# A change to a kernel

A Trainium2 kernel in raw Bass. Each change is traced through the code before it is run; then its result is given, and at the end why.

## The inputs

The reference program's inputs, by name, type and shape:

~~~text
x: float32 [8, 256, 512]
cond_2048: float32 [8, 512]
L0_cond_W_emb: float32 [512, 1024]
L0_cond_b_emb: float32 [1024]
L0_cond_g_norm: float32 [512]
L0_cond_W_qkv: float32 [512, 1536]
L0_cond_g_q: float32 [32]
L0_cond_g_k: float32 [32]
L0_cond_W_out: float32 [512, 512]
L0_ffn_kernel: float32 [512, 512]
L0_ffn_bias: float32 [512]
L1_cond_W_ih: float32 [512, 1536]
L1_cond_W_hh: float32 [512, 1536]
L1_cond_b_ih: float32 [1536]
L1_cond_b_hh: float32 [1536]
L1_ffn_router_weight: float32 [64, 512]
L1_ffn_e_bias: float32 [64]
L1_ffn_w_gate: float32 [64, 512, 176]
L1_ffn_w_up: float32 [64, 512, 176]
L1_ffn_w_down: float32 [64, 176, 512]
L1_ffn_sh_gate: float32 [512, 176]
L1_ffn_sh_up: float32 [512, 176]
L1_ffn_sh_down: float32 [176, 512]
~~~

## The kernel

This version passes the check below. Parts that the changes do not touch are left out, as marked.

~~~python
from contextlib import ExitStack
import concourse.bass as bass
from concourse import mybir
P = 128
F32 = mybir.dt.float32
BF16 = mybir.dt.bfloat16
I32 = mybir.dt.int32
U32 = mybir.dt.uint32
ALU = mybir.AluOpType
ACT = mybir.ActivationFunctionType
AX = mybir.AxisListType
B, T, D = 8, 256, 512
N = B * T
KC = D // P
NT = N // P
TB = T // P
HEADS = 16
DH = D // HEADS
HPC = P // DH
# ... lines 20 to 29 left out
QMAX = 127.0
MAGIC = 12582912.0
# ... lines 32 to 34 left out
class Chain:
    def __init__(self, eng, sem, base=0):
        self.eng, self.sem, self.base, self.n = eng, sem, base, 0
    def __call__(self, ins):
        self.n += 1
        ins.then_inc(self.sem, 1)
        self.eng.wait_ge(self.sem, self.base + self.n)
PRIME = 1
PRIME_DMA = 16
class Kernel:
# ... lines 45 to 49 left out
    def build(self):
        with ExitStack() as ctx:
            nc = self.nc
            self.x = ctx.enter_context(nc.sbuf_tensor("x", [P, NT, D], F32))
            self.ident = ctx.enter_context(nc.sbuf_tensor("ident", [P, P], F32))
            self.ones = ctx.enter_context(nc.sbuf_tensor("ones", [P, P], F32))
            self.bank = [ctx.enter_context(nc.psum_tensor(f"bank{i}", [P, 512], F32)) for i in range(8)]
            self.xT = ctx.enter_context(nc.sbuf_tensor("xT", [P, KC, N], F32))
            with ExitStack() as c0:
                self.layer0(c0)
            with ExitStack() as c1:
                self.gru(c1)
            with ExitStack() as c2:
                self.router(c2)
            with ExitStack() as c3:
                self.experts(c3)
    def layer0(self, ctx):
        nc, io, x, ident, ones, bank, xT = self.nc, self.io, self.x, self.ident, self.ones, self.bank, self.xT
        def sb(name, shape, dt=F32):
            return ctx.enter_context(nc.sbuf_tensor(name, shape, dt))
# ... lines 70 to 76 stand in the diff
        biasrow = sb("biasrow", [P, D])
        modG = sb("modG", [P, KC, B])
        modS = sb("modS", [P, KC, B])
        kq = sb("kq", [P, KC, D], BF16)
        krow = sb("krow", [P, D])
        rin = sb("rin", [P, NT])
        epsc = sb("epsc", [P, 1])
        setup = ExitStack()
        def tmp_sb(name, shape, dt=F32):
            return setup.enter_context(nc.sbuf_tensor(name, shape, dt))
        wemb = tmp_sb("wemb", [P, KC, 2 * D])
        condT = tmp_sb("condT", [P, KC, B])
# ... lines 89 to 102 left out
        ld_x, ld_w, ld_k = [sem(f"ld_x{i}") for i in range(NT // 4)], sem("ld_w"), sem("ld_k")
        c_id, c_ready = sem("c_id"), sem("c_ready")
        emb_done, mod_chain, ss_act, ss_done, rms_done = (
            sem("emb_done"), sem("mod_chain"), sem("ss_act"), sem("ss_done"), sem("rms_done"))
        krow_done, diag_ready = sem("krow_done"), sem("diag_ready")
        with nc.Block() as block:
            @block.sync
            def _(sp):
# ... lines 111 to 115 left out
                sp.dma_start(wqkv[:], io["W_qkv"].rearrange("(k p) n -> p k n", p=P)).then_inc(ld_k, 16)
            @block.scalar
            def _(act):
                act.dma_start(bembc[:], io["b_emb"]).then_inc(ld_w, 16)
                act.dma_start(gnc[:], io["g_norm"]).then_inc(ld_w, 16)
                for r in range(HPC):
                    act.dma_start(gcol[DH * r:DH * r + DH, 0:1], io["g_q"]).then_inc(ld_w, 16)
                    act.dma_start(gcol[DH * r:DH * r + DH, 1:2], io["g_k"]).then_inc(ld_w, 16)
                act.dma_start(kern[:], io["kernel"].rearrange("(k p) n -> p k n", p=P)).then_inc(ld_k, 16)
                act.dma_start(kernT[:], io["kernelT"].rearrange("(k p) n -> p k n", p=P)).then_inc(ld_k, 16)
                act.dma_start(wout[:], io["W_out"].rearrange("(k p) n -> p k n", p=P)).then_inc(ld_k, 16)
                act.dma_start(biasrow[:], io["ffn_bias"].partition_broadcast(P)).then_inc(ld_k, 16)
                for t in range(1, NT, 2):
# ... lines 129 to 131 left out
                    nc.scalar.activation(sqa[:], x[:, t, :], ACT.Square, accum_out=ssq[:, t:t + 1]
                                         ).then_inc(ss_act, 1)
                act.wait_ge(ss_act, NT // 2)
                act.wait_ge(ss_done, NT // 2)
                act.wait_ge(c_ready, 1)
                nc.scalar.activation(rms[:], ssq[:], ACT.Sqrt, bias=epsc[:], scale=1.0 / D).then_inc(rms_done, 1)
            @block.gpsimd
            def _(pool):
                nc.gpsimd.memset(ident[:], 0.0).then_inc(c_id, 1)
                nc.gpsimd.memset(identb[:], 0.0).then_inc(c_id, 1)
                pool.wait_ge(c_id, 2)
                for m in (ident, identb):
# ... lines 144 to 156 stand in the diff
                for k in range(KC):
                    nc.vector.tensor_scalar(modG[:, k, :], emb[:, k, :], bembc[:, k:k + 1], 1.0, ALU.add, ALU.add)
                    last = nc.vector.tensor_scalar(modS[:, k, :], emb[:, KC + k, :], bembc[:, KC + k:KC + k + 1],
                                                   None, ALU.add)
                step(last)
                for k in range(KC):
                    nc.vector.tensor_scalar(modG[:, k, :], modG[:, k, :], gnc[:, k:k + 1], None, ALU.mult)
                nc.vector.tensor_scalar(gcol[:, 0:1], gcol[:, 0:1], float(DH) ** -0.5, None, ALU.mult)
                for t in range(0, NT, 2):
                    dve.wait_ge(ld_x[t // 4], 16)
                    if t:
                        dve.wait_ge(ss_done, t // 2)
                    nc.vector.tensor_tensor_reduce(sqd[:], x[:, t, :], x[:, t, :], 1.0, 0.0, ALU.mult, ALU.add,
# ... lines 170 to 176 left out
                for k in range(KC):
                    if k:
                        dve.wait_ge(krow_done, k)
                    nc.vector.tensor_scalar(diag[:], ident[:], kcol[:, k:k + 1], None, ALU.mult).then_inc(diag_ready, 1)
# ... lines 181 to 187 left out
                am, z, inv = bqs[:, 0:1], bqs[:, 1:2], bqs[:, 2:3]
# ... lines 189 to 202 left out
            def _(pe):
                pe.wait_ge(ld_w, 16 * (4 + 2 * HPC))
                for m in range(2 * KC):
                    for k in range(KC):
                        last = nc.tensor.matmul(bank[0][:, m * B:(m + 1) * B], wemb[:, k, m * P:(m + 1) * P],
                                                condT[:, k, :], start=(k == 0), stop=(k == KC - 1))
                last.then_inc(emb_done, 1)
                pe.wait_ge(c_ready, 1)
                for k in range(KC):
                    pe.wait_ge(diag_ready, k + 1)
                    nc.tensor.matmul(bank[1][:, k * P:(k + 1) * P], ones[:], diag[:], start=True, stop=True
                                     ).then_inc(krow_done, 1)
# ... lines 215 to 482 stand in the diff
        def sb(name, shape, dt=F32):
            return ctx.enter_context(nc.sbuf_tensor(name, shape, dt))
        def sem(name):
            return ctx.enter_context(nc.semaphore("g_" + name))
        gi = sb("gi", [P, 2, TC, NG * GB])
        wih = sb("wih", [P, KC, NG * D])
        whh = sb("whh", [P, KC, NG * D])
        bic = sb("bic", [P, NG * KC])
        bhc = sb("bhc", [P, NG * KC])
        bhn = sb("bhn", [P, KC, B])
# ... lines 493 to 502 left out
        ld = sem("ld")
        bias_ready, gi_done, gi_kept = sem("bias_ready"), sem("gi_done"), sem("gi_kept")
        h_ready, rn_done, z_done, rn_kept, z_kept = (
            sem("h_ready"), sem("rn_done"), sem("z_done"), sem("rn_kept"), sem("z_kept"))
        r_folded, n_folded, z_folded = sem("r_folded"), sem("n_folded"), sem("z_folded")
        r_ready, n_ready, z_ready, t1_ready, t2_ready, dh_ready, zd_ready, h_kept = (
            sem("r_ready"), sem("n_ready"), sem("z_ready"), sem("t1_ready"), sem("t2_ready"), sem("dh_ready"),
            sem("zd_ready"), sem("h_kept"))
# ... lines 511 to 520 left out
        with nc.Block() as block:
            @block.sync
            def _(sp):
                sp.dma_start(bic[:], io["b_ih"]).then_inc(ld, 16)
                sp.dma_start(bhc[:], io["b_hh"]).then_inc(ld, 16)
                sp.dma_start(hT[:, :, 0:B], io["condT"].rearrange("(k p) b -> p k b", p=P)).then_inc(ld, 16)
# ... lines 527 to 529 left out
            def _(pe):
# ... lines 531 to 600 left out
            def _(act):
                with act.Fori(0, NCH) as c:
                    for s in range(TC):
# ... lines 604 to 608 left out
                        nc.scalar.activation(rg[:], FR[:, 0:GB], ACT.Tanh, scale=0.5).then_inc(r_ready, 1)
                        act.wait_ge(z_done, t + 1)
                        nc.scalar.copy(gh[:, 2, :], ZB[:, 0:P]).then_inc(z_kept, 1)
# ... lines 612 to 614 left out
                        nc.scalar.activation(zg[:], FZ[s % 2][:, 0:GB], ACT.Tanh, scale=0.5).then_inc(z_ready, 1)
            @block.vector
            def _(dve):
                dve.wait_ge(ld, 80)
                nc.vector.memset(hT[:, :, B:32], 0.0).then_inc(h_ready, 1)
# ... lines 620 to 626 left out
                def keep_input(n, p, g):
                    dve.wait_ge(gi_done, n + 1)
                    nc.vector.tensor_tensor(
# ... lines 630 to 632 left out
                        ALU.add).then_inc(gi_kept, 1)
                def chunk(c, p, final):
                    dve.wait_ge(gi_kept, (c + 1) * NG)
                    for s in range(TC):
# ... lines 637 to 641 left out
                        nc.vector.scalar_tensor_tensor(out=t1[:], in0=rg[:], scalar=1.0, in1=FN[:, 0:GB],
                                                       op0=ALU.add, op1=ALU.mult).then_inc(t1_ready, 1)
# ... lines 644 to 665 left out
            def _(pool):
# ... lines 667 to 671 left out
    def router(self, ctx):
        nc, io, x, ident, ones, bank, hT = self.nc, self.io, self.x, self.ident, self.ones, self.bank, self.xT
        def sb(name, shape, dt=F32):
            return ctx.enter_context(nc.sbuf_tensor(name, shape, dt))
        def sem(name):
            return ctx.enter_context(nc.semaphore("r_" + name))
# ... lines 678 to 681 left out
        before = sb("before", [P, P], BF16)
        onesb = sb("onesb", [P, P], BF16)
# ... lines 684 to 689 left out
        rows = sb("rows", [P, D])
# ... lines 691 to 731 left out
        with nc.Block() as block:
            @block.sync
            def _(sp):
# ... lines 735 to 752 left out
            def _(pool):
# ... lines 754 to 781 left out
            def _(pe):
# ... lines 783 to 809 left out
            def _(act):
# ... lines 811 to 821 left out
            def _(dve):
# ... lines 823 to 884 left out
    def experts(self, ctx):
        nc, io, ident, bank = self.nc, self.io, self.ident, self.bank
        def sb(name, shape, dt=F32):
            return ctx.enter_context(nc.sbuf_tensor(name, shape, dt))
        def sem(name):
            return ctx.enter_context(nc.semaphore("e_" + name))
# ... lines 891 to 909 left out
        xT_done, xT_ready, gu_done, sig_ready, gs_ready, ah_ready, ahT_done, ahT_ready, y_done, y_ready = (
            sem("xT_done"), sem("xT_ready"), sem("gu_done"), sem("sig_ready"), sem("gs_ready"), sem("ah_ready"),
# ... lines 912 to 918 left out
        with nc.Block() as block:
            @block.sync
            def _(sp):
# ... lines 922 to 937 left out
            def _(pool):
# ... lines 939 to 973 left out
            def _(pe):
# ... lines 975 to 1019 left out
            def _(act):
# ... lines 1021 to 1042 left out
            def _(dve):
# ... lines 1044 to 1084 left out
def program(nc, shapes):
    io = {n: nc.dram_tensor("in_" + n, s, dt, kind="ExternalInput").ap() for n, (s, dt) in shapes.items()}
# ... lines 1087 to 1097 left out
~~~

## The check

Each version is built for the chip and then run in the instruction-level simulator with its race detector on. The run must end, and the outputs must be finite and agree with the reference within bounds. A version can fail by a data race, a semaphore race, a deadlock, NaN or inf, wrong values, a read of memory that it has not written, or a refusal by the build. The simulator fills memory that was never written with NaN and refuses most reads of bytes that still belong to an earlier tile. The race detector takes semaphore waits and drains, with what follows from them, as order. Queue order serves between TensorE's matmuls and transposes, except in the row-tile case below; on another engine it does not order a compute instruction's write after an earlier compute instruction's read, whatever the distance. It also counts as data races, when nothing orders them, two engines on one PSUM bank and 32-partition quadrant, reads included; two matmuls from different row tiles of one tiling mode into one bank and quadrant; and two Pool instructions in which different Q7 cores both read or both write the same 16 partitions, the cores being counted from each operand's start partition. A wait on an engine's compute instruction covers its earlier compute instructions. Most reads of SBUF or PSUM bytes last written under another tensor's name are refused, padding included.

## Change 1, to the kernel above

~~~diff
--- before.py
+++ after.py
@@ -70,7 +70,7 @@
         def sem(name):
             return ctx.enter_context(nc.semaphore("a_" + name))
         identb = sb("identb", [P, P], BF16)
-        headmean = sb("headmean", [P, P])
+        onesb = sb("onesb", [P, P], BF16)
         gcol = sb("gcol", [P, 2])
         wqkv = sb("wqkv", [P, KC, 3 * D])
         wout = sb("wout", [P, KC, D])
@@ -144,13 +144,11 @@
                     nc.gpsimd.affine_select(out=m[:], in_=m[:], compare_op=ALU.not_equal, fill=1.0, base=0,
                                             pattern=[[-1, P]], channel_multiplier=1)
                 nc.gpsimd.memset(ones[:], 1.0)
+                nc.gpsimd.memset(onesb[:], 1.0)
                 nc.gpsimd.memset(epsc[:], RMS_EPS).then_inc(c_ready, 1)
             @block.vector
             def _(dve):
                 step = Chain(dve, mod_chain)
-                step(nc.vector.memset(headmean[:], 0.0))
-                for r in range(HPC):
-                    nc.vector.memset(headmean[DH * r:DH * r + DH, DH * r:DH * r + DH], 1.0 / DH)
                 dve.wait_ge(ld_w, 16 * (4 + 2 * HPC))
                 dve.wait_ge(emb_done, 1)
                 emb = bank[0][:, 0:2 * KC * B].rearrange("p (m b) -> p m b", b=B)
@@ -215,268 +213,379 @@
         setup.close()
         xr = sb("xr", [P, TB, D])
         xnT = sb("xnT", [P, KC, T])
-        sq = sb("sq", [P, 2, T])
-        rs = sb("rs", [P, 2, T])
-        ri = sb("ri", [P, 2, T])
-        qk = sb("qk", [P, 2 * KC, T])
-        v = sb("v", [P, TB, D])
-        nmax = sb("nmax", [P, KC, HPC * TB])
-        esum = sb("esum", [P, KC, HPC * TB])
-        erec = sb("erec", [P, KC, HPC * TB])
-        prob = sb("prob", [P, 2, HPC, TB, T])
-        probT = sb("probT", [P, HPC, TB, T])
+        sq = sb("sq", [P, TB, 2 * D])
+        ss = sb("ss", [P, TB, 2 * HEADS])
+        rt = sb("rt", [P, TB, 2 * HEADS])
+        ri = sb("ri", [P, TB, 2 * HEADS])
+        qkn = sb("qkn", [P, TB, 2 * D])
+        qT = sb("qT", [P, KC, T])
+        kT = sb("kT", [P, KC, T])
+        v = sb("v", [P, TB, HEADS, DH + 1])
+        nmax = sb("nmax", [P, KC, TB, HPC])
+        nmb = sb("nmb", [P, TB, KC, P], BF16)
+        nmT = sb("nmT", [P, KC, T], BF16)
+        pT = sb("pT", [P, HPC, TB, T])
+        orc = sb("orc", [P, KC, TB, HPC])
+        o = sb("o", [P, TB, D])
         oT = sb("oT", [P, KC, T])
         yq = sb("yq", [P, TB, D])
         ys = sb("ys", [P, TB, 8])
         qn = sb("qn", [P, TB, D], BF16)
-        qT = sb("qT", [P, TB, KC, P], BF16)
+        qnT = sb("qnT", [P, TB, KC, P], BF16)
         zt = sb("zt", [P, TB, D])
         x1s = sb("x1s", [P, TB, D])
-        G, S, PVB = bank[0:2], bank[2:6], bank[6]
-        XB = [bank[7][:, :].bitcast(BF16), bank[6][:, :].bitcast(BF16)]
-        xr_ready, xT_done, xn_ready = sem("xr_ready"), sem("xT_done"), sem("xn_ready")
-        qk_done, sq_ready, ms_done, rs_ready, ri_ready, qk_ready = (
-            sem("qk_done"), sem("sq_ready"), sem("ms_done"), sem("rs_ready"), sem("ri_ready"), sem("qk_ready"))
-        v_done, v_ready = sem("v_done"), sem("v_ready")
-        sc_done, max_ready, exp_ready, rec_ready, prob_ready = (
-            sem("sc_done"), sem("max_ready"), sem("exp_ready"), sem("rec_ready"), sem("prob_ready"))
-        pT_done, pT_ready, pv_done, oT_ready = sem("pT_done"), sem("pT_ready"), sem("pv_done"), sem("oT_ready")
-        y_done, yc, q_ready, qT_done, qT_ready, acc_done, x1_ready, x1T_done, x1T_ready, x1_kept = (
-            sem("y_done"), sem("yc"), sem("q_ready"), sem("qT_done"), sem("qT_ready"), sem("acc_done"),
+        G, S, A = bank[0:2], bank[2:6], bank[6:8]
+        GB16 = [g[:].bitcast(BF16) for g in G]
+        NMB = A[0][:].bitcast(BF16)
+        xr_ready, xT_done, xn_act, xn_dve = sem("xr_ready"), sem("xT_done"), sem("xn_act"), sem("xn_dve")
+        qk_done, sq_ready, ss_ready, rt_ready, ri_ready, qkn_ready = (
+            sem("qk_done"), sem("sq_ready"), sem("ss_ready"), sem("rt_ready"), sem("ri_ready"), sem("qkn_ready"))
+        v_ones, v_done, v_ready = sem("v_ones"), sem("v_done"), sem("v_ready")
+        qT_done, qT_ready, kT_done, kT_ready = sem("qT_done"), sem("qT_ready"), sem("kT_done"), sem("kT_ready")
+        s_done, max_ready, hi_ready, nm_ready, nmT_done, nmT_ready = (
+            sem("s_done"), sem("max_ready"), sem("hi_ready"), sem("nm_ready"), sem("nmT_done"), sem("nmT_ready"))
+        st_done, exp_ready, pv_done, orc_ready, o_ready, oT_done, oT_ready = (
+            sem("st_done"), sem("exp_ready"), sem("pv_done"), sem("orc_ready"), sem("o_ready"), sem("oT_done"),
+            sem("oT_ready"))
+        y_done, yc, q_ready, qnT_done, qnT_ready, acc_done, x1_ready, x1T_done, x1T_ready, x1_kept = (
+            sem("y_done"), sem("yc"), sem("q_ready"), sem("qnT_done"), sem("qnT_ready"), sem("acc_done"),
             sem("x1_ready"), sem("x1T_done"), sem("x1T_ready"), sem("x1_kept"))
-        M2 = 2 * KC
-        NP_ = KC * HPC
-        YSTEPS = 30
+        YSTEPS = 24
         with nc.Block() as block:
             @block.tensor
             def _(pe):
-                with pe.Fori(0, B) as b:
-                    pe.wait_ge(x1T_ready, PRIME + b * TB)
+                def project(f, h):
+                    if h == 0:
+                        pe.wait_ge(oT_ready, f * 2 + 2)
+                    for k in range(KC):
+                        last = nc.tensor.matmul(G[h][:], oT[:, k, h * P:(h + 1) * P], wout[:, k, :],
+                                                start=(k == 0), stop=(k == KC - 1))
+                    last.then_inc(y_done, 1)
+                def turn_quantised(f, h):
+                    pe.wait_ge(q_ready, f * TB + h + 1)
+                    for k in range(KC):
+                        last = nc.tensor.transpose(GB16[h][:, k * P:(k + 1) * P], qn[:, h, k * P:(k + 1) * P], identb[:])
+                    last.then_inc(qnT_done, 1)
+                def feed(f, h):
+                    pe.wait_ge(qnT_ready, f * TB + h + 1)
+                    for k in range(KC):
+                        last = nc.tensor.matmul(G[h][:], qnT[:, h, k, :], kq[:, k, :],
+                                                start=(k == 0), stop=(k == KC - 1))
+                    last.then_inc(acc_done, 1)
+                def turn_x1(f, h):
+                    pe.wait_ge(x1_ready, f * TB + h + 1)
+                    for k in range(KC):
+                        last = nc.tensor.transpose(G[h][:, k * P:(k + 1) * P], x1s[:, h, k * P:(k + 1) * P], ident[:])
+                    last.then_inc(x1T_done, 1)
+                def scores(b, m):
+                    if m % 2 == 0:
+                        pe.wait_ge(qT_ready, b * 2 + m // 2 + 1)
+                        pe.wait_ge(kT_ready, b * 2 + m // 2 + 1)
+                    for r in range(HPC):
+                        if m:
+                            pe.wait_ge(max_ready, b * HEADS + (m - 1) * HPC + r + 1)
+                        rows = slice(DH * r, DH * r + DH)
+                        for h in range(TB):
+                            last = nc.tensor.matmul(S[r][:, h * T:(h + 1) * T], qT[rows, m, h * P:(h + 1) * P],
+                                                    kT[rows, m, :], start=True, stop=True)
+                        last.then_inc(s_done, 1)
+                def turn_max(b, m):
+                    pe.wait_ge(nm_ready, b * KC + m + 1)
+                    if m:
+                        pe.wait_ge(nmT_ready, b * KC + m)
                     for h in range(TB):
-                        pe.wait_ge(xr_ready, b * TB + h + 1)
-                        for k in range(KC):
-                            last = nc.tensor.transpose(G[h][:, k * P:(k + 1) * P], xr[:, h, k * P:(k + 1) * P], ident[:])
+                        last = nc.tensor.transpose(NMB[:, (m % 2) * T + h * P:(m % 2) * T + (h + 1) * P],
+                                                   nmb[:, h, m, :], identb[:])
+                    last.then_inc(nmT_done, 1)
+                def scores_t(b, n):
+                    m, r = n // HPC, n % HPC
+                    if r == 0:
+                        pe.wait_ge(nmT_ready, b * KC + m + 1)
+                    if m == 0:
+                        pe.wait_ge(max_ready, b * HEADS + (KC - 1) * HPC + r + 1)
+                    else:
+                        pe.wait_ge(exp_ready, b * HEADS + n - HPC + 1)
+                    rows = slice(DH * r, DH * r + DH)
+                    for kt in range(TB):
+                        nc.tensor.matmul(S[r][:, kt * T:(kt + 1) * T], kT[rows, m, kt * P:(kt + 1) * P],
+                                         qT[rows, m, :], start=True, stop=False)
+                        last = nc.tensor.matmul(S[r][:, kt * T:(kt + 1) * T], onesb[rows, :], nmT[rows, m, :],
+                                                start=False, stop=True)
+                    last.then_inc(st_done, 1)
+                def values(b, n):
+                    m, r = n // HPC, n % HPC
+                    pe.wait_ge(exp_ready, b * HEADS + n + 1)
+                    if r == 0 and m == 1:
+                        pe.wait_ge(nmT_ready, b * KC + KC)
+                    if r == 0 and m >= 2:
+                        pe.wait_ge(o_ready, b * KC + m - 1)
+                    for h in range(TB):
+                        c = (h * HPC + r) * (DH + 1)
+                        for kt in range(TB):
+                            last = nc.tensor.matmul(A[(m + 1) % 2][:, c:c + DH + 1], pT[:, r, kt, h * P:(h + 1) * P],
+                                                    v[:, kt, n, :], start=(kt == 0), stop=(kt == TB - 1))
+                    last.then_inc(pv_done, 1)
+                def turn(b, f):
+                    if f is not None:
+                        pe.wait_ge(x1T_ready, PRIME + f * TB)
+                    pe.wait_ge(xr_ready, b * TB + TB)
+                    for g in range(2):
+                        for k in (2 * g, 2 * g + 1):
+                            for h in range(TB):
+                                last = nc.tensor.transpose(G[g][:, (k % 2) * T + h * P:(k % 2) * T + (h + 1) * P],
+                                                           xr[:, h, k * P:(k + 1) * P], ident[:])
                         last.then_inc(xT_done, 1)
-                    pe.wait_ge(xn_ready, b * TB + TB)
-                    def head_ms(m):
-                        pe.wait_ge(sq_ready, b * M2 + m + 1)
-                        if m >= 2:
-                            pe.wait_ge(rs_ready, b * M2 + m - 1)
-                        nc.tensor.matmul(S[m % 2][:, 0:T], headmean[:], sq[:, m % 2, :], start=True, stop=True
-                                         ).then_inc(ms_done, 1)
-                    for m in range(M2):
-                        if m >= 2:
-                            pe.wait_ge(qk_ready, b * M2 + m - 1)
-                        for k in range(KC):
-                            last = nc.tensor.matmul(G[m % 2][:, 0:T], wqkv[:, k, m * P:(m + 1) * P], xnT[:, k, :],
-                                                    start=(k == 0), stop=(k == KC - 1))
+                    pe.wait_ge(xn_act, b + 1)
+                    pe.wait_ge(xn_dve, b + 1)
+                    for h in range(TB):
+                        for s in range(2):
+                            for k in range(KC):
+                                last = nc.tensor.matmul(S[2 * h + s][:], xnT[:, k, h * P:(h + 1) * P],
+                                                        wqkv[:, k, s * D:(s + 1) * D],
+                                                        start=(k == 0), stop=(k == KC - 1))
                         last.then_inc(qk_done, 1)
-                        if m:
-                            head_ms(m - 1)
+                    if f is not None:
+                        pe.wait_ge(oT_ready, f * 2 + 2)
                     for h in range(TB):
                         for k in range(KC):
-                            last = nc.tensor.matmul(S[2 + h][:], xnT[:, k, h * P:(h + 1) * P], wqkv[:, k, 2 * D:3 * D],
+                            last = nc.tensor.matmul(A[h][:], xnT[:, k, h * P:(h + 1) * P], wqkv[:, k, 2 * D:3 * D],
                                                     start=(k == 0), stop=(k == KC - 1))
                         last.then_inc(v_done, 1)
-                        if h == 0:
-                            head_ms(M2 - 1)
-                    def scores(m):
-                        if m == 0:
-                            pe.wait_ge(qk_ready, b * M2 + M2)
-                            pe.wait_ge(v_ready, b * TB + TB)
-                        for q in range(TB):
-                            for r in range(HPC):
-                                if q == 0 and m:
-                                    pe.wait_ge(exp_ready, b * NP_ * TB + (m - 1) * HPC * TB + r * TB + TB)
-                                rows = slice(DH * r, DH * r + DH)
-                                last = nc.tensor.matmul(S[r][:, q * T:(q + 1) * T], qk[rows, m, q * P:(q + 1) * P],
-                                                        qk[rows, KC + m, :], start=True, stop=True)
-                                if q == TB - 1:
-                                    last.then_inc(sc_done, 1)
-                    scores(0)
-                    for m in range(KC):
-                        if m + 1 < KC:
-                            scores(m + 1)
-                        for r in range(HPC):
-                            n = m * HPC + r
-                            pe.wait_ge(prob_ready, b * NP_ + n + 1)
-                            if n >= 2:
-                                pe.wait_ge(pT_ready, b * NP_ + n - 1)
-                            for kt in range(TB):
-                                for q in range(TB):
-                                    c = kt * T + q * P
-                                    last = nc.tensor.transpose(G[r % 2][:, c:c + P],
-                                                               prob[:, m % 2, r, q, kt * P:(kt + 1) * P], ident[:])
-                            last.then_inc(pT_done, 1)
-                        pe.wait_ge(pT_ready, b * NP_ + (m + 1) * HPC)
-                        if m:
-                            pe.wait_ge(oT_ready, b * KC + m)
-                        for kt in range(TB):
-                            for r in range(HPC):
-                                hd = (m * HPC + r) * DH
-                                last = nc.tensor.matmul(PVB[DH * r:DH * r + DH, (m % 2) * T:(m % 2 + 1) * T],
-                                                        v[:, kt, hd:hd + DH], probT[:, r, kt, :],
-                                                        start=(kt == 0), stop=(kt == TB - 1))
-                        last.then_inc(pv_done, 1)
-                    pe.wait_ge(oT_ready, b * KC + KC)
+                    pe.wait_ge(qkn_ready, b * TB + TB)
+                    for g in range(2):
+                        for s, (dst, done) in enumerate(((G[g], qT_done), (A[g], kT_done))):
+                            if s:
+                                pe.wait_ge(v_ready, b * TB + g + 1)
+                            for m in (2 * g, 2 * g + 1):
+                                for h in range(TB):
+                                    c = (m % 2) * T + h * P
+                                    last = nc.tensor.transpose(dst[:, c:c + P],
+                                                               qkn[:, h, s * D + m * P:s * D + (m + 1) * P], ident[:])
+                            last.then_inc(done, 1)
+                    scores(b, 0)
+                    scores(b, 1)
+                    if f is not None:
+                        project(f, 0)
+                    turn_max(b, 0)
+                    scores(b, 2)
+                    if f is not None:
+                        project(f, 1)
+                    turn_max(b, 1)
+                    scores(b, 3)
+                    turn_max(b, 2)
+                    for n in range(HEADS + 2):
+                        if n < HEADS:
+                            scores_t(b, n)
+                        if n == 2:
+                            turn_max(b, 3)
+                        if n >= 2:
+                            values(b, n - 2)
+                        if f is not None:
+                            if n in (2, 4):
+                                turn_quantised(f, n // 2 - 1)
+                            if n in (5, 7):
+                                feed(f, (n - 5) // 2)
+                            if n in (HEADS - 3, HEADS + 1):
+                                turn_x1(f, 0 if n < HEADS else 1)
+                    for g in range(2):
+                        pe.wait_ge(o_ready, b * KC + g + 3)
+                        for m in (2 * g, 2 * g + 1):
+                            for h in range(TB):
+                                c = (m % 2) * T + h * P
+                                last = nc.tensor.transpose(A[(g + 1) % 2][:, c:c + P], o[:, h, m * P:(m + 1) * P], ident[:])
+                        last.then_inc(oT_done, 1)
+                turn(0, None)
+                with pe.Fori(1, B) as b:
+                    turn(b, b - 1)
+                for h in range(TB):
+                    if h == 0:
+                        pe.wait_ge(x1T_ready, PRIME + (B - 1) * TB)
+                    project(B - 1, h)
+                for stage in (turn_quantised, feed, turn_x1):
                     for h in range(TB):
-                        for k in range(KC):
-                            last = nc.tensor.matmul(S[h][:], oT[:, k, h * P:(h + 1) * P], wout[:, k, :],
-                                                    start=(k == 0), stop=(k == KC - 1))
-                        last.then_inc(y_done, 1)
-                    for h in range(TB):
-                        pe.wait_ge(q_ready, b * TB + h + 1)
-                        for k in range(KC):
-                            last = nc.tensor.transpose(XB[h][:, k * P:(k + 1) * P],
-                                                       qn[:, h, k * P:(k + 1) * P], identb[:])
-                        last.then_inc(qT_done, 1)
-                    for h in range(TB):
-                        pe.wait_ge(qT_ready, b * TB + h + 1)
-                        for k in range(KC):
-                            last = nc.tensor.matmul(S[2 + h][:], qT[:, h, k, :], kq[:, k, :],
-                                                    start=(k == 0), stop=(k == KC - 1))
-                        last.then_inc(acc_done, 1)
-                    for h in range(TB):
-                        pe.wait_ge(x1_ready, b * TB + h + 1)
-                        for k in range(KC):
-                            last = nc.tensor.transpose(G[h][:, k * P:(k + 1) * P], x1s[:, h, k * P:(k + 1) * P], ident[:])
-                        last.then_inc(x1T_done, 1)
+                        stage(B - 1, h)
             @block.scalar
             def _(act):
                 act.sem_inc(x1T_ready, PRIME)
-                with act.Fori(0, B) as b:
-                    def root(m):
-                        act.wait_ge(ms_done, b * M2 + m + 1)
-                        if m >= 2:
-                            act.wait_ge(ri_ready, b * M2 + m - 1)
-                        nc.scalar.activation(rs[:, m % 2, :], S[m % 2][:, 0:T], ACT.Sqrt, bias=epsc[:]
-                                             ).then_inc(rs_ready, 1)
-                    for m in range(M2):
-                        act.wait_ge(qk_done, b * M2 + m + 1)
-                        nc.scalar.activation(sq[:, m % 2, :], G[m % 2][:, 0:T], ACT.Square).then_inc(sq_ready, 1)
-                        if m:
-                            root(m - 1)
-                    root(M2 - 1)
+                def keep_quantised(f, h):
+                    act.wait_ge(qnT_done, f * TB + h + 1)
+                    nc.scalar.copy(qnT[:, h, :, :], GB16[h][:, 0:D].rearrange("p (k q) -> p k q", k=KC)
+                                   ).then_inc(qnT_ready, 1)
+                def keep_x1(f, h):
+                    act.wait_ge(x1T_done, f * TB + h + 1)
+                    nc.scalar.copy(xT[:, :, bass.ds(f * T + h * P, P)],
+                                   G[h][:].rearrange("p (k q) -> p k q", k=KC)).then_inc(x1T_ready, 1)
+                def keep_max(b, m):
+                    act.wait_ge(nmT_done, b * KC + m + 1)
+                    nc.scalar.copy(nmT[:, m, :], NMB[:, (m % 2) * T:(m % 2 + 1) * T]).then_inc(nmT_ready, 1)
+                def turn(b, f):
+                    act.wait_ge(xT_done, b * 2 + 1)
+                    for k in range(2):
+                        last = nc.scalar.activation(xnT[:, k, :], G[0][:, k * T:(k + 1) * T], ACT.Identity,
+                                                    bias=modS[:, k, bass.ds(b, 1)], scale=modG[:, k, bass.ds(b, 1)])
+                    last.then_inc(xn_act, 1)
+                    for h in range(TB):
+                        act.wait_ge(qk_done, b * TB + h + 1)
+                        for s in range(2):
+                            last = nc.scalar.activation(sq[:, h, s * D:(s + 1) * D], S[2 * h + s][:], ACT.Square)
+                        last.then_inc(sq_ready, 1)
+                        act.wait_ge(ss_ready, b * TB + h + 1)
+                        nc.scalar.activation(rt[:, h, :], ss[:, h, :], ACT.Sqrt, bias=epsc[:], scale=1.0 / DH
+                                             ).then_inc(rt_ready, 1)
                     for h in range(TB):
                         act.wait_ge(v_done, b * TB + h + 1)
-                        nc.scalar.copy(v[:, h, :], S[2 + h][:]).then_inc(v_ready, 1)
-                    def exps(m):
-                        if m >= 2:
-                            act.wait_ge(pT_done, b * NP_ + (m - 1) * HPC)
-                        for r in range(HPC):
-                            act.wait_ge(max_ready, b * NP_ + m * HPC + r + 1)
-                            for q in range(TB):
-                                c = r * TB + q
-                                nc.scalar.activation(prob[:, m % 2, r, q, :], S[r][:, q * T:(q + 1) * T], ACT.Exp,
-                                                     bias=nmax[:, m, c:c + 1], accum_out=esum[:, m, c:c + 1]
-                                                     ).then_inc(exp_ready, 1)
-                    def turn(m):
-                        if m:
-                            act.wait_ge(pv_done, b * KC + m)
-                        for r in range(HPC):
-                            act.wait_ge(pT_done, b * NP_ + m * HPC + r + 1)
-                            nc.scalar.copy(probT[:, r, :, :], G[r % 2][:].rearrange("p (k q) -> p k q", k=TB)
-                                           ).then_inc(pT_ready, 1)
-                    exps(0)
-                    for m in range(KC):
-                        if m + 1 < KC:
-                            exps(m + 1)
-                        turn(m)
+                        nc.scalar.copy(v[:, h, :, 0:DH], A[h][:].rearrange("p (n d) -> p n d", d=DH)
+                                       ).then_inc(v_ready, 1)
+                    for g in range(2):
+                        act.wait_ge(qT_done, b * 2 + g + 1)
+                        nc.scalar.activation(qT[:, 2 * g:2 * g + 2, :], G[g][:].rearrange("p (k q) -> p k q", k=2),
+                                             ACT.Identity, scale=gcol[:, 0:1]).then_inc(qT_ready, 1)
+                    for m in range(KC - 1):
+                        keep_max(b, m)
+                    for n in range(HEADS):
+                        act.wait_ge(st_done, b * HEADS + n + 1)
+                        if n >= HPC:
+                            act.wait_ge(pv_done, b * HEADS + n - HPC + 1)
+                        nc.scalar.activation(pT[:, n % HPC, :, :], S[n % HPC][:].rearrange("p (k q) -> p k q", k=TB),
+                                             ACT.Exp).then_inc(exp_ready, 1)
+                        if n == 2:
+                            keep_max(b, KC - 1)
+                        if f is not None and n in (3, 5):
+                            keep_quantised(f, (n - 3) // 2)
+                        if f is not None and n == HEADS - 1:
+                            keep_x1(f, 0)
+                    if f is not None:
+                        keep_x1(f, 1)
+                    for g in range(2):
+                        act.wait_ge(oT_done, b * 2 + g + 1)
+                        nc.scalar.copy(oT[:, 2 * g:2 * g + 2, :], A[(g + 1) % 2][:].rearrange("p (k q) -> p k q", k=2)
+                                       ).then_inc(oT_ready, 1)
+                turn(0, None)
+                with act.Fori(1, B) as b:
+                    turn(b, b - 1)
+                for stage in (keep_quantised, keep_x1):
                     for h in range(TB):
-                        act.wait_ge(qT_done, b * TB + h + 1)
-                        nc.scalar.copy(qT[:, h, :, :], XB[h][:, 0:D].rearrange("p (k q) -> p k q", k=KC)
-                                       ).then_inc(qT_ready, 1)
-                    for h in range(TB):
-                        act.wait_ge(x1T_done, b * TB + h + 1)
-                        nc.scalar.copy(xT[:, :, bass.ds(b * T + h * P, P)],
-                                       G[h][:].rearrange("p (k q) -> p k q", k=KC)).then_inc(x1T_ready, 1)
+                        stage(B - 1, h)
             @block.vector
             def _(dve):
-                with dve.Fori(0, B) as b:
+                nc.vector.memset(v[:, :, :, DH:DH + 1], 1.0).then_inc(v_ones, 1)
+                def scale(step, h, c):
+                    am, z, inv = ys[:, h, c:c + 1], ys[:, h, c + 1:c + 2], ys[:, h, c + 2:c + 3]
+                    step(nc.vector.tensor_scalar(z, am, 0.0, None, ALU.is_equal))
+                    step(nc.vector.scalar_tensor_tensor(out=am, in0=am, scalar=1.0 / QMAX, in1=z,
+                                                        op0=ALU.mult, op1=ALU.add))
+                    step(nc.vector.reciprocal(inv, am))
+                    return am, inv
+                def quantise(f, h, step):
+                    dve.wait_ge(y_done, f * TB + h + 1)
+                    step(nc.vector.tensor_reduce(ys[:, h, 0:1], G[h][:], AX.X, ALU.max, apply_absolute_value=True))
+                    _, inv = scale(step, h, 0)
+                    step(nc.vector.tensor_scalar(yq[:, h, :], G[h][:], inv, MAGIC, ALU.mult, ALU.add))
+                    nc.vector.tensor_scalar(qn[:, h, :], yq[:, h, :], MAGIC, None, ALU.subtract).then_inc(q_ready, 1)
+                def feed_forward(f, h, step):
+                    dve.wait_ge(acc_done, f * TB + h + 1)
+                    step(nc.vector.scalar_tensor_tensor(out=zt[:, h, :], in0=G[h][:], scalar=ys[:, h, 0:1],
+                                                        in1=krow[:], op0=ALU.mult, op1=ALU.mult))
+                    step(nc.vector.tensor_tensor(zt[:, h, :], zt[:, h, :], biasrow[:], ALU.add))
+                    step(nc.vector.tensor_reduce(ys[:, h, 4:5], zt[:, h, :], AX.X, ALU.max))
+                    step(nc.vector.tensor_scalar(ys[:, h, 4:5], ys[:, h, 4:5], 0.0, None, ALU.max))
+                    s2, inv2 = scale(step, h, 4)
+                    if h == 0:
+                        dve.wait_ge(x1_kept, PRIME + f * TB)
+                    step(nc.vector.tensor_scalar(zt[:, h, :], zt[:, h, :], 0.0, inv2, ALU.max, ALU.mult))
+                    step(nc.vector.tensor_scalar(zt[:, h, :], zt[:, h, :], MAGIC, MAGIC, ALU.add, ALU.subtract))
+                    nc.vector.scalar_tensor_tensor(out=x1s[:, h, :], in0=zt[:, h, :], scalar=s2,
+                                                   in1=x[:, f * TB + h, :], op0=ALU.mult, op1=ALU.add
+                                                   ).then_inc(x1_ready, 1)
+                def keep_o(b, m):
+                    dve.wait_ge(pv_done, b * HEADS + (m + 1) * HPC)
+                    pv = A[(m + 1) % 2][:, 0:TB * HPC * (DH + 1)].rearrange("p (h r d) -> p h r d", h=TB, d=DH + 1)
+                    nc.vector.reciprocal(orc[:, m, :, :], pv[:, :, :, DH]).then_inc(orc_ready, 1)
+                    dve.wait_ge(orc_ready, b * KC + m + 1)
                     for h in range(TB):
-                        nc.vector.tensor_scalar(xr[:, h, :], x[:, b * TB + h, :],
-                                                rin[:, bass.ds(b * TB + h, 1)], None, ALU.mult).then_inc(xr_ready, 1)
+                        last = nc.vector.tensor_tensor(
+                            o[:, h, m * P:(m + 1) * P].rearrange("p (r d) -> p r d", d=DH), pv[:, h, :, 0:DH],
+                            orc[:, m, h, :].unsqueeze(2).broadcast_to([P, HPC, DH]), ALU.mult)
+                    last.then_inc(o_ready, 1)
+                def turn(b, f):
+                    step = f is not None and Chain(dve, yc, f * YSTEPS)
+                    dve.wait_ge(xT_done, b * 2 + 2)
+                    for k in (2, 3):
+                        last = nc.vector.tensor_scalar(xnT[:, k, :], G[1][:, (k - 2) * T:(k - 1) * T],
+                                                       modG[:, k, bass.ds(b, 1)], modS[:, k, bass.ds(b, 1)],
+                                                       ALU.mult, ALU.add)
+                    last.then_inc(xn_dve, 1)
                     for h in range(TB):
-                        dve.wait_ge(xT_done, b * TB + h + 1)
-                        for k in range(KC):
-                            last = nc.vector.tensor_scalar(xnT[:, k, h * P:(h + 1) * P], G[h][:, k * P:(k + 1) * P],
-                                                           modG[:, k, bass.ds(b, 1)], modS[:, k, bass.ds(b, 1)],
-                                                           ALU.mult, ALU.add)
-                        last.then_inc(xn_ready, 1)
-                    for m in range(M2):
-                        dve.wait_ge(rs_ready, b * M2 + m + 1)
-                        nc.vector.reciprocal(ri[:, m % 2, :], rs[:, m % 2, :]).then_inc(ri_ready, 1)
-                        dve.wait_ge(ri_ready, b * M2 + m + 1)
-                        g = gcol[:, 0:1] if m < KC else gcol[:, 1:2]
-                        nc.vector.scalar_tensor_tensor(out=qk[:, m, :], in0=G[m % 2][:, 0:T], scalar=g,
-                                                       in1=ri[:, m % 2, :], op0=ALU.mult, op1=ALU.mult
-                                                       ).then_inc(qk_ready, 1)
-                    def maxes(m):
-                        for r in range(HPC):
-                            dve.wait_ge(sc_done, b * NP_ + m * HPC + r + 1)
-                            nc.vector.tensor_reduce(nmax[:, m, r * TB:(r + 1) * TB],
-                                                    S[r][:].rearrange("p (q k) -> p q k", q=TB), AX.X, ALU.max,
-                                                    negate=True).then_inc(max_ready, 1)
-                    def normalise(m):
-                        dve.wait_ge(exp_ready, (b * NP_ + (m + 1) * HPC) * TB)
-                        nc.vector.reciprocal(erec[:, m, :], esum[:, m, :]).then_inc(rec_ready, 1)
-                        dve.wait_ge(rec_ready, b * KC + m + 1)
-                        for r in range(HPC):
-                            for q in range(TB):
-                                c = r * TB + q
-                                last = nc.vector.tensor_scalar(prob[:, m % 2, r, q, :], prob[:, m % 2, r, q, :],
-                                                               erec[:, m, c:c + 1], None, ALU.mult)
-                            last.then_inc(prob_ready, 1)
-                    def keep_o(m):
-                        dve.wait_ge(pv_done, b * KC + m + 1)
-                        nc.vector.tensor_copy(oT[:, m, :], PVB[:, (m % 2) * T:(m % 2 + 1) * T]).then_inc(oT_ready, 1)
-                    maxes(0)
-                    for m in range(KC):
-                        if m + 1 < KC:
-                            maxes(m + 1)
-                        normalise(m)
-                        if m:
-                            keep_o(m - 1)
-                    keep_o(KC - 1)
-                    step = Chain(dve, yc, b * YSTEPS)
-                    def scale(h, c):
-                        am, z, inv = ys[:, h, c:c + 1], ys[:, h, c + 1:c + 2], ys[:, h, c + 2:c + 3]
-                        step(nc.vector.tensor_scalar(z, am, 0.0, None, ALU.is_equal))
-                        step(nc.vector.scalar_tensor_tensor(out=am, in0=am, scalar=1.0 / QMAX, in1=z,
-                                                            op0=ALU.mult, op1=ALU.add))
-                        step(nc.vector.reciprocal(inv, am))
-                        return am, inv
+                        dve.wait_ge(sq_ready, b * TB + h + 1)
+                        nc.vector.tensor_reduce(ss[:, h, :], sq[:, h, :].rearrange("p (n d) -> p n d", d=DH),
+                                                AX.X, ALU.add).then_inc(ss_ready, 1)
+                        dve.wait_ge(rt_ready, b * TB + h + 1)
+                        nc.vector.reciprocal(ri[:, h, :], rt[:, h, :]).then_inc(ri_ready, 1)
+                        dve.wait_ge(ri_ready, b * TB + h + 1)
+                        for s in range(2):
+                            last = nc.vector.tensor_tensor(
+                                qkn[:, h, s * D:(s + 1) * D].rearrange("p (n d) -> p n d", d=DH),
+                                S[2 * h + s][:].rearrange("p (n d) -> p n d", d=DH),
+                                ri[:, h, s * HEADS:(s + 1) * HEADS].unsqueeze(2).broadcast_to([P, HEADS, DH]), ALU.mult)
+                        last.then_inc(qkn_ready, 1)
+                    for g in range(2):
+                        dve.wait_ge(kT_done, b * 2 + g + 1)
+                        nc.vector.tensor_scalar(kT[:, 2 * g:2 * g + 2, :], A[g][:].rearrange("p (k q) -> p k q", k=2),
+                                                gcol[:, 1:2], None, ALU.mult).then_inc(kT_ready, 1)
+                    for n in range(HEADS):
+                        dve.wait_ge(s_done, b * HEADS + n + 1)
+                        nc.vector.tensor_reduce(nmax[:, n // HPC, :, n % HPC], S[n % HPC][:].rearrange("p (h k) -> p h k", h=TB),
+                                                AX.X, ALU.max, negate=True).then_inc(max_ready, 1)
+                    if f is not None:
+                        quantise(f, 0, step)
+                        quantise(f, 1, step)
+                    keep_o(b, 0)
+                    if f is not None:
+                        feed_forward(f, 0, step)
+                    keep_o(b, 1)
+                    if f is not None:
+                        feed_forward(f, 1, step)
+                        self.ysteps = step.n
+                    keep_o(b, 2)
+                    keep_o(b, 3)
+                turn(0, None)
+                with dve.Fori(1, B) as b:
+                    turn(b, b - 1)
+                step = Chain(dve, yc, (B - 1) * YSTEPS)
+                for stage in (quantise, feed_forward):
                     for h in range(TB):
-                        dve.wait_ge(y_done, b * TB + h + 1)
-                        step(nc.vector.tensor_reduce(ys[:, h, 0:1], S[h][:], AX.X, ALU.max, apply_absolute_value=True))
-                        _, inv = scale(h, 0)
-                        step(nc.vector.tensor_scalar(yq[:, h, :], S[h][:], inv, None, ALU.mult))
-                        step(nc.vector.tensor_scalar(yq[:, h, :], yq[:, h, :], MAGIC, None, ALU.add))
-                        nc.vector.tensor_scalar(qn[:, h, :], yq[:, h, :], MAGIC, None, ALU.subtract).then_inc(q_ready, 1)
-                    for h in range(TB):
-                        dve.wait_ge(acc_done, b * TB + h + 1)
-                        step(nc.vector.scalar_tensor_tensor(out=zt[:, h, :], in0=S[2 + h][:], scalar=ys[:, h, 0:1],
-                                                            in1=krow[:], op0=ALU.mult, op1=ALU.mult))
-                        step(nc.vector.tensor_tensor(zt[:, h, :], zt[:, h, :], biasrow[:], ALU.add))
-                        step(nc.vector.tensor_reduce(ys[:, h, 4:5], zt[:, h, :], AX.X, ALU.max))
-                        step(nc.vector.tensor_scalar(ys[:, h, 4:5], ys[:, h, 4:5], 0.0, None, ALU.max))
-                        s2, inv2 = scale(h, 4)
-                        if h == 0:
-                            dve.wait_ge(x1_kept, PRIME + b * TB)
-                        step(nc.vector.tensor_scalar(zt[:, h, :], zt[:, h, :], 0.0, inv2, ALU.max, ALU.mult))
-                        step(nc.vector.tensor_scalar(zt[:, h, :], zt[:, h, :], MAGIC, MAGIC, ALU.add, ALU.subtract))
-                        nc.vector.scalar_tensor_tensor(out=x1s[:, h, :], in0=zt[:, h, :], scalar=s2,
-                                                       in1=x[:, b * TB + h, :], op0=ALU.mult, op1=ALU.add
-                                                       ).then_inc(x1_ready, 1)
-                    assert step.n <= YSTEPS, step.n
-                    self.ysteps = step.n
+                        stage(B - 1, h, step)
             @block.gpsimd
             def _(pool):
                 pool.sem_inc(x1_kept, PRIME)
-                with pool.Fori(0, B) as b:
+                def scale_x(b):
                     for h in range(TB):
-                        pool.wait_ge(x1_ready, b * TB + h + 1)
-                        nc.gpsimd.tensor_copy(x[:, b * TB + h, :], x1s[:, h, :]).then_inc(x1_kept, 1)
+                        nc.gpsimd.tensor_scalar(xr[:, h, :], x[:, b * TB + h, :],
+                                                rin[:, bass.ds(b * TB + h, 1)], None, ALU.mult).then_inc(xr_ready, 1)
+                def keep_x1(f):
+                    for h in range(TB):
+                        pool.wait_ge(x1_ready, f * TB + h + 1)
+                        nc.gpsimd.tensor_copy(x[:, f * TB + h, :], x1s[:, h, :]).then_inc(x1_kept, 1)
+                def turn(b, f, last_one=False):
+                    if not last_one:
+                        pool.wait_ge(xT_done, b * 2 + 2)
+                        scale_x(b + 1)
+                    for m in range(KC):
+                        pool.wait_ge(max_ready, b * HEADS + (m + 1) * HPC)
+                        nc.gpsimd.tensor_copy(nmb[:, :, m, 0::DH], nmax[:, m, :, :]).then_inc(hi_ready, 1)
+                        pool.wait_ge(hi_ready, 1 + b * KC + m + 1)
+                        nc.gpsimd.tensor_tensor(nmb[:, :, m, 1::DH], nmax[:, m, :, :], nmb[:, :, m, 0::DH],
+                                                ALU.subtract).then_inc(nm_ready, 1)
+                    if f is not None:
+                        keep_x1(f)
+                nc.gpsimd.memset(nmb[:], 0.0).then_inc(hi_ready, 1)
+                scale_x(0)
+                pool.wait_ge(hi_ready, 1)
+                turn(0, None)
+                with pool.Fori(1, B - 1) as b:
+                    turn(b, b - 1)
+                turn(B - 1, B - 2, last_one=True)
+                keep_x1(B - 1)
         assert self.ysteps == YSTEPS, self.ysteps
     def gru(self, ctx):
         nc, io, ident, bank, xT = self.nc, self.io, self.ident, self.bank, self.xT
~~~

### Trace

1. The hunks in order.
 - Layer0 constants: `headmean` [P,P] F32 goes and `onesb` [P,P] BF16 comes in.
 - Pool: adds `memset(onesb[:], 1.0)` before the `c_ready` increment. DVE: the `headmean` memsets go, one of them a `step`.
 - Buffers: `sq`, `ss`, `rt`, `ri`, `qkn`, `qT`, `kT`, `v` (33 columns per head), `nmb`, `nmT`, `pT`, `orc`, `o`. Banks become G = 0..1, S = 2..5, A = 6..7, and NMB is A[0] seen as BF16.
 - Semaphores are renamed, and `YSTEPS` goes from 30 to 24.
 - PE, ACT, DVE and Pool bodies are rewritten as `turn(0, None)`, a `Fori` over the rest, and an epilogue; batch f = b-1 is finished inside turn b.
 - The closing line `assert self.ysteps == YSTEPS, self.ysteps` stays.

2. Removed `headmean` step. `step = Chain(dve, mod_chain)` has base 0 and counts itself, so one step fewer moves both the increment and the wait. The only printed users of `headmean` go as well. `onesb` is written before the `epsc` memset that raises `c_ready`. PE reads it in the next Block; PE's `pe.wait_ge(c_ready, 1)` covers earlier Pool instructions. Closed.

3. G banks. Can `transpose(G[g]...)` in turn b meet ACT still reading x1 of b-2? PE waits `x1T_ready >= PRIME + f*TB`. At b=3, f=2 that is 5: the prime plus four copies, for f=0 and f=1, which were all issued in turns 1 and 2. `qT` transposes follow `xn_act`, `xn_dve` and `qkn_ready`. `project(f, 0)` follows `qT_ready` b*2+1 from `scores(b, 0)`, and `project(f, 1)` follows b*2+2 from `scores(b, 2)`. Then `q_ready`, `qnT_ready` and `x1_ready` part the later writers from the readers. Closed.

4. S banks. `scores(b, m)` for m >= 1 waits `max_ready` b*16+(m-1)*4+r+1, the reader of the same S[r]. `scores_t` at n=0..3 waits max 12+r+1, and at n=4 waits `exp_ready` b*16+1. Row tile r writes only S[r], so different row tiles of one mode never share a bank. The next turn's full-row matmuls come after `values(b, 15)` waited for `exp_ready` b*16+16. The accumulate pair has `start=True, stop=False` and then `start=False`, with no other `start` in that bank between them. The Trainium skill's PSUM page says `first_mm` clears bits over the whole bank but not data, so the finished kt=0 half survives. Closed.

5. A banks. v copies release A[g] through `v_ready`, and `kT_ready` b*2+1 precedes `turn_max(b, 0)` on A[0]. `turn_max(b, m)` waits `nmT_ready` b*4+m. `values` with m=0 uses A[1]; m=1 uses A[0] after `nmT_ready` b*4+4; m=2 waits `o_ready` b*4+1 and m=3 waits b*4+2. The oT transposes wait b*4+3 for A[1] and b*4+4 for A[0]. The next v matmul waits `oT_ready` f*2+2. Closed.

6. Ones column. Nobody waits on `v_ones`; can PE read column 32 of v unordered? DVE raises `xn_dve` later, PE waits `xn_dve`, and a wait on an engine's compute instruction covers its earlier compute instructions. Closed.

7. nmb. The memset increments `hi_ready` to 1, and the hi copy for (b, m) brings it to 1+b*4+m+1, which is the value waited for. Each core works on its own partitions. Rows 32r and 32r+1 of the transpose hold hi and lo, the other rows are zero, and a K=32 product with ones gives -max to about 16 bits. The same shift enters numerator and denominator. Rewriting nmb in b+1 follows `max_ready`, which follows `s_done` on PE after turn b's transposes. Closed.

8. Deadlock. PE n=2 waits `q_ready` f*2+1; DVE reaches `quantise` after its 16 maxes, all fed by `scores(b, 0)` to `scores(b, 3)`. Feed at n=5 needs `qnT_ready`, which ACT gives after exp 3; the transpose was at PE n=2. `values(b, 8)` at n=10 needs `keep_o(b, 0)`, whose `pv_done` b*16+4 arrives at n=5. Turn_x1 at n=13 needs `feed_forward(f, 0)`, whose `acc_done` came at n=5 and whose `x1_kept` target 1+f*2 is met by Pool in turn b-1. No cycle.

9. The chain count. Is 24 the number of `step` calls per batch?
 - `scale` makes three: `is_equal`, the `scalar_tensor_tensor`, `reciprocal`.
 - `quantise` makes the `tensor_reduce` (1), `scale` (3) and `step(nc.vector.tensor_scalar(yq[:, h, :], G[h][:], inv, MAGIC, ALU.mult, ALU.add))` (1), so 5. The `qn` write uses `q_ready` instead.
 - `feed_forward` makes the `zt` product, the bias add, the `tensor_reduce` and the max with 0.0 (4), `scale` (3), the relu-scale and the MAGIC round (2), so 9. The `x1s` write uses `x1_ready`.
 - In `turn(b, f)` the calls run 5, 10, 19, 28, and then `self.ysteps = step.n` stores 28.

10. The count checked against the old code: `quantise` had separate multiply and MAGIC add, so 6, and 2*(6+9) = 30, equal to the old `YSTEPS = 30`. Merging them removes one step per tile, two per batch: 28, not 24. The method matches the passing constant.

11. What 24 does. The `Fori` body is traced with f not None, so `self.ysteps` is 28 whatever the schedule. The epilogue makes a fresh chain and does not rewrite it. After the Block, `assert self.ysteps == YSTEPS, self.ysteps` compares 28 with 24 and raises while the program is being built. Without it the bases would also be wrong: at f=1 the first wait is for 25, while the semaphore already stands at 28, so chained DVE steps would lose their waits. The assertion comes before any run.

12. Weighing. Banks, row tiles, nmb and the turn pipeline close on their waits. The step constant fails with certainty at build time, ahead of any race in simulation. The forecast is that the build stops with an AssertionError carrying 28.

Verdict before the run: the build refuses it (chance of passing: 3 in 100).

### Result

The version was refused by the build.

~~~text
AssertionError: 28
  line 1204, in kernel: program(nc, {n: (a.shape, mybir.dt.from_np(a.dtype)) for n, a in arrays.items()})
  line 1197, in program: Kernel(nc, io, out).build()
  line 59, in build: self.layer0(c0)
  line 589, in layer0: assert self.ysteps == YSTEPS, self.ysteps
~~~

## Trying a fix

Steps 9 to 11 found this fault. The 28 in `AssertionError: 28` is `self.ysteps`, two tiles of 5 + 9 chained calls; change 1 set `YSTEPS = 24`. Only that constant is wrong: both `Chain` bases in the vector body take their stride from it.

~~~diff
--- before.py
+++ after.py
@@ -251,5 +251,5 @@
             sem("y_done"), sem("yc"), sem("q_ready"), sem("qnT_done"), sem("qnT_ready"), sem("acc_done"),
             sem("x1_ready"), sem("x1T_done"), sem("x1T_ready"), sem("x1_kept"))
-        YSTEPS = 24
+        YSTEPS = 28
         with nc.Block() as block:
             @block.tensor
~~~

With 28, `self.ysteps` equals `YSTEPS`, and batch f waits for f*28+1 to f*28+28, exactly what its steps add to `yc`. The epilogue starts at 7*28 = 196 and ends at 224, below the old 240. No buffer or count elsewhere moves. The remaining risk is what the assertion hid: a race in the rewritten turns, or values shifted by the bf16 pair for the maxima. The recounted waits order the banks and buffers, so a pass is likely. Chance of passing: 89 in 100.

The patched version was refused by the build.

~~~text
ValueError: Tensor name 'onesb' already used (TensorDebugInfo(tensor_name='onesb', format='NC', shape=VecI64([128, 128])))
  line 1197, in program: Kernel(nc, io, out).build()
  line 63, in build: self.router(c2)
  line 792, in router: onesb = sb("onesb", [P, P], BF16)
  line 784, in sb: return ctx.enter_context(nc.sbuf_tensor(name, shape, dt))
~~~

### A second try, on top of the first

The first fault is gone: the build has passed the step-count assertion in `layer0` and gone through `gru` into `router`. Another fault, which the assertion hid, now shows. The message refuses `sb("onesb", [P, P], BF16)` in `router` because a tensor named `onesb` exists. Change 1 set this off with its own `onesb = sb("onesb", [P, P], BF16)` in `layer0`. Closing the `ExitStack` c0 before `gru` returns the space but evidently leaves the name taken. Both `sem` helpers add a prefix, "a_" and "r_"; the two `sb` helpers pass the name bare, so the strings meet. A repair can give one tensor a name of its own. The new one in `layer0` is the place, since `router` is outside the change; the Python variable can stay. No other newly added name clashes with a printed allocation.

~~~diff
--- before.py
+++ after.py
@@ -71,5 +71,5 @@
             return ctx.enter_context(nc.semaphore("a_" + name))
         identb = sb("identb", [P, P], BF16)
-        onesb = sb("onesb", [P, P], BF16)
+        onesb = sb("a_onesb", [P, P], BF16)
         gcol = sb("gcol", [P, 2])
         wqkv = sb("wqkv", [P, KC, 3 * D])
~~~

The string `a_onesb` meets no printed name, and the Pool memset and the matmuls in `scores_t` reach the tensor through the unchanged variable, so no size or order moves. One risk is a second clash: short new names such as `ss`, `rt` or `o` could recur in left-out lines of `router` or `experts`. The other is the simulation itself, which has not yet run. The recounted waits favour a pass. Chance of passing: 82 in 100.

The patched version passed the check.

The patched version passed the check, though it was not run on a chip. The two lines together suffice; the second message shows that the stride alone does not, so "Only that constant is wrong" in the first try is false: the name `onesb` was wrong too. The patch cures both faults, adds no wait and gives up nothing of the change. Renaming the `onesb` of `router` would likely have served as well; no run tried it.

## Why change 1 failed

The rule comes from the code: the base of each batch's chain is a fixed stride times the batch number, so the stride must equal the increments per batch. Before the change the two agreed. The stride is a cure and not a silenced check, since the bases of the loop and of the epilogue both use it.

The second rule comes from the build's refusal: a tensor name passed to `nc.sbuf_tensor` as the `sb` helpers here pass it must be unique in the whole program, even when the earlier tensor's scope has closed. Before the change only `router` used this one.

On a chip. The build refuses this version, so no program exists and nothing reaches a chip.

The trace in hindsight. The forecast was right, with the right cause for the message it met. Steps 9 to 11 decided it, and the count holds. The trace did not look at tensor names: step 1 lists the new `onesb` without comparing it with the one in `router`, and the first refusal hid that clash. The patched version's pass fits the bank, row-tile and deadlock arguments of steps 3 to 5 and 8. It also fits step 6: no wait on `v_ones` was added, and the ones column raised no race. Step 11's consequence of wrong bases, a first wait for 25 with the semaphore at 28, follows from `self.base + self.n` and was not run.

To carry over. When a rewrite adds, merges or drops chained steps whose semaphore base is a per-iteration constant, recount every `step` call on the traced path, nested helpers and tile loops included, and compare the total with the constant and its assertion. Check each new tensor name against the whole program too, because a build that stops early hides a later clash.
